# A change to a kernel

A Trainium2 kernel in Tile for eight cores. Each change is traced through the code before it is run; then its result is given, and at the end why.

## The inputs

From the reference program:

~~~python
kernel_name = 'mk_early_fusion_d1_tok_img1024_r4_550f61'
~~~

The reference program's inputs, by name, type and shape, before any split over the cores:

~~~text
x: bfloat16 [16, 3, 256, 256]
txt: bfloat16 [16, 128, 256]
L0_tok_scharr: bfloat16 [2, 1, 3, 3]
L0_attn_qkv_w: bfloat16 [768, 256]
L0_attn_qkv_b: bfloat16 [768]
L0_attn_proj_w: bfloat16 [256, 256]
L0_attn_proj_b: bfloat16 [256]
L0_ffn_gate_w: bfloat16 [8, 256]
L0_ffn_gate_b: bfloat16 [8]
L0_ffn_w1: bfloat16 [8, 256, 352]
L0_ffn_b1: bfloat16 [8, 352]
L0_ffn_w3: bfloat16 [8, 256, 352]
L0_ffn_b3: bfloat16 [8, 352]
L0_ffn_w2: bfloat16 [8, 352, 256]
L0_ffn_b2: bfloat16 [8, 256]
L0_ffn_sw1: bfloat16 [256, 352]
L0_ffn_sb1: bfloat16 [352]
L0_ffn_sw3: bfloat16 [256, 352]
L0_ffn_sb3: bfloat16 [352]
L0_ffn_sw2: bfloat16 [352, 256]
L0_ffn_sb2: bfloat16 [256]
~~~

## The kernel

This version passes the check below.

~~~python
from contextlib import nullcontext
import math
import numpy as np
import ml_dtypes
import concourse.bass as bass
from concourse import mybir
from concourse.replica_groups import get_cc_xor_peer_info
from concourse.dve_ops import TENSOR_TENSOR_REDUCE
BF = mybir.dt.bfloat16
F32 = mybir.dt.float32
FR = mybir.dt.float32r
F16 = mybir.dt.float16
I32 = mybir.dt.int32
U16 = mybir.dt.uint16
U32 = mybir.dt.uint32
AF = mybir.ActivationFunctionType
OP = mybir.AluOpType
AX = mybir.AxisListType
SHARD = ("core_a", "core_b", "hbm")
E, D, H, HEADS = 8, 256, 352, 16
HT = [(0, 128), (128, 128), (224, 128)]
CAP = 384
SUM_RECIP_MIN, SUM_RECIP_MAX = 1e-30, 1e25
ENGINES = (mybir.EngineType.PE, mybir.EngineType.Activation, mybir.EngineType.DVE)
SCHEDULE = """
t1 t0 t1 wa f0! f0 f0 f1 f0 f1 f0 f0 f1 wb f0 f1 f0 f0 f0 f1 f0 f0 f1 f0 f0 f1 f1 f1 f0 f1 f0
e0 f1! e0 e0 f1! f1! e0 f1! e0 e0 f1! e0 f1! e1 e1 e1 e0 e0 e1 e0 e0 e0 e1 e0 e1 e1 e1 e0 e1 e0 e1 e0 e0 e1 e1! e1! e1
"""
PITCH = 392
SPLIT = 4
ROUND16 = 1.5 * 2.0 ** 27
SLOPES = [(2.0 ** -0.5) ** k for k in range(1, 17)]
GRAY = (0.2989, 0.587, 0.114)
def input_shard_spec():
    return {"x": (SHARD, None, None, None), "txt": (SHARD, None, None)}
def _consts():
    bf = ml_dtypes.bfloat16
    p = np.arange(128)
    ident = np.eye(128, dtype=np.float32)
    eu = (p[None, :] == p[:, None] + 1).astype(np.float32)
    el = (p[None, :] == p[:, None] - 1).astype(np.float32)
    par = (p // 16) % 2
    before = (p[:, None] < p[None, :]).astype(np.float32)
    cb = np.concatenate([ident, eu, el, before, np.ones((128, 128))], axis=1).astype(bf)
    ch = np.concatenate([np.tile(p % 16, (128, 1)), np.tile(16 * np.arange(192), (128, 1))], axis=1).astype(np.float16)
    c = np.arange(192)
    rel = (p[:, None] - c[None, :]).astype(np.float32)
    ok = (rel <= 0) & (rel > -64)
    alibi = np.stack([np.where(ok, 4.0 * sl * rel, -1e30) for sl in SLOPES], axis=1).astype(bf)
    masks = np.stack([1.0 - par, par], axis=1).astype(np.float32)
    low = (p[:, None] % 16 == p[None, :] % 16).astype(np.float32)
    high = 1.0 * (p[:, None] // 16 == np.arange(8)[None, :])
    tok = (p[:, None] + 128 * np.arange(3)[None, :])
    base = np.tile(CAP * np.arange(8), (128, 1))
    iota8 = np.tile(np.arange(8), (128, 1))
    cf = np.concatenate([masks, ident, low, high, tok, base, iota8], axis=1).astype(np.float32)
    return cb, cf, ch, alibi.reshape(128, -1)
def kernel(tc, ins, outs):
    nc = tc.nc
    out = outs[0]
    cb_np, cf_np, ch_np, al_np = _consts()
    al_d = nc.inline_tensor(al_np, name="al")
    ch_d = nc.inline_tensor(ch_np, name="ch")
    cb_d = nc.inline_tensor(cb_np, name="cb")
    cf_d = nc.inline_tensor(cf_np, name="cf")
    with (
        tc.sbuf_pool(name="const", bufs=1) as cp,
        tc.sbuf_pool(name="work", bufs=2) as wp,
        tc.psum_pool(name="ps", bufs=6) as pp,
        tc.psum_pool(name="acc", bufs=1) as ap_,
    ):
        def ps(dtype=F32, cols=512):
            return pp.tile([128, cols], dtype, name="ps", tag="ps")
        half = cp.tile([128, 3], F32, name="half")
        nc.gpsimd.memset(half[:], -0.5)
        nc.scalar.preload_act_table_set("natural_log_exp_and_others")
        sc = cp.tile([128, 18], BF, name="sc")
        nc.scalar.dma_start(sc[:], ins["L0_tok_scharr"][:, :, :, :].rearrange("a b c d -> (a b c d)").partition_broadcast(128))
        cb = cp.tile([128, cb_np.shape[1]], BF, name="cbt")
        tokb = wp.tile([128, 7680], BF, name="tokb", tag="P1", bufs=1)
        xin = tokb[:, 0:3072].rearrange("p (b c n) -> p b c n", b=2, c=3)
        mats = tokb[:, 3072:7680].bitcast(FR).rearrange("p (a b n) -> p a b n", a=3, b=6)
        nc.sync.dma_start(xin[:, 0], ins["x"][0].rearrange("c (p t) w -> p c (t w)", t=2))
        nc.sync.dma_start(cb[:], cb_d[:, :])
        nc.sync.dma_start(xin[:, 1], ins["x"][1].rearrange("c (p t) w -> p c (t w)", t=2))
        cfull = cp.tile([128, cf_np.shape[1]], F32, name="cft")
        nc.scalar.dma_start(cfull[:], cf_d[:, :])
        ch = cp.tile([128, 320], F16, name="cht")
        nc.scalar.dma_start(ch[:], ch_d[:, :])
        txt = cp.tile([128, 2, 256], BF, name="txt")
        nc.sync.dma_start(txt[:], ins["txt"][:, :, :].rearrange("b p d -> p b d"))
        qkvw = cp.tile([128, 6, 256], BF, name="qkvw")
        nc.sync.dma_start(qkvw[:], ins["L0_attn_qkv_w"][:, :].rearrange("(o p) d -> p o d", p=128))
        W = cp.tile([128, HEADS, 192], BF, name="W")
        nc.sync.dma_start(W[:].rearrange("p h n -> p (h n)"), al_d[:, :])
        qkvb = cp.tile([6, 128], BF, name="qkvb")
        nc.sync.dma_start(qkvb[:], ins["L0_attn_qkv_b"][:].rearrange("(o p) -> o p", p=128))
        bvb = cp.tile([128, 256], BF, name="bvb")
        nc.sync.dma_start(bvb[:], ins["L0_attn_qkv_b"][512:768].partition_broadcast(128))
        projw = cp.tile([128, 2, 256], BF, name="projw")
        nc.sync.dma_start(projw[:], ins["L0_attn_proj_w"][:, :].rearrange("(o p) d -> p o d", p=128))
        pbb = cp.tile([128, 256], BF, name="pbb")
        nc.sync.dma_start(pbb[:], ins["L0_attn_proj_b"][:].partition_broadcast(128))
        gatew = cp.tile([8, 256], BF, name="gatew")
        nc.sync.dma_start(gatew[:], ins["L0_ffn_gate_w"][:, :])
        gbb = cp.tile([128, 8], BF, name="gbb")
        nc.sync.dma_start(gbb[:], ins["L0_ffn_gate_b"][:].partition_broadcast(128))
        bias = cp.tile([128, 352], BF, name="bias")
        nc.gpsimd.memset(bias[:], 0.0)
        nc.sync.dma_start(bias[0:8], ins["L0_ffn_b1"][:, :])
        nc.sync.dma_start(bias[8:16], ins["L0_ffn_b3"][:, :])
        nc.sync.dma_start(bias[16:17], ins["L0_ffn_sb1"][:].unsqueeze(0))
        nc.sync.dma_start(bias[17:18], ins["L0_ffn_sb3"][:].unsqueeze(0))
        b2a = cp.tile([9, 256], BF, name="b2a")
        nc.sync.dma_start(b2a[0:8], ins["L0_ffn_b2"][:, :])
        nc.sync.dma_start(b2a[8:9], ins["L0_ffn_sb2"][:].unsqueeze(0))
        w1 = cp.tile([128, 9, 2, 352], BF, name="w1")
        w3 = cp.tile([128, 9, 2, 352], BF, name="w3")
        w2 = cp.tile([128, 9, 3, 256], BF, name="w2")
        nc.sync.dma_start(w1[:, 8], ins["L0_ffn_sw1"][:, :].rearrange("(c p) h -> p c h", p=128))
        nc.sync.dma_start(w3[:, 8], ins["L0_ffn_sw3"][:, :].rearrange("(c p) h -> p c h", p=128))
        nc.sync.dma_start(w2[:, 8, 0:2], ins["L0_ffn_sw2"][0:256, :].rearrange("(c p) d -> p c d", p=128))
        nc.gpsimd.memset(w2[0:32, :, 2], 0.0)
        nc.sync.dma_start(w2[32:128, 8, 2], ins["L0_ffn_sw2"][256:352, :])
        for e0 in range(0, 8, 2):
            nc.sync.dma_start(w1[:, e0:e0 + 2], ins["L0_ffn_w1"][e0:e0 + 2].rearrange("e (c p) h -> p e c h", p=128))
            nc.sync.dma_start(w3[:, e0:e0 + 2], ins["L0_ffn_w3"][e0:e0 + 2].rearrange("e (c p) h -> p e c h", p=128))
            for e in (e0, e0 + 1):
                nc.sync.dma_start(w2[:, e, 0:2], ins["L0_ffn_w2"][e, 0:256].rearrange("(c p) d -> p c d", p=128))
            nc.sync.dma_start(w2[32:128, e0:e0 + 2, 2], ins["L0_ffn_w2"][e0:e0 + 2, 256:352].rearrange("e p d -> p e d"))
        ident, eu, el = cb[:, 0:128], cb[:, 128:256], cb[:, 256:384]
        before, ones = cb[:, 384:512], cb[:, 512:640]
        iota16, iotahi = ch[:, 0:128], ch[:, 128:320]
        cf = cfull[:]
        low, high, tok = cf[:, 130:258], cf[:, 258:266], cf[:, 266:269]
        base8, iota8 = cf[:, 269:277], cf[:, 277:285]
        msk, identf = cf[:, 0:2], cf[:, 2:130]
        s3 = cp.tile([128, 2, 3, 3], BF, name="s3")
        nc.vector.tensor_scalar(s3[:].rearrange("p a b c -> p (a b c)"), sc[:], 0.5, None, OP.mult)
        s3f = cp.tile([128, 2, 3, 3], F32, name="s3f")
        nc.vector.tensor_scalar(s3f[:].rearrange("p a b c -> p (a b c)"), sc[:], 0.5, None, OP.mult)
        tmpm = wp.tile([128, 2, 6, 128], F32, name="tmpm", tag="P0", bufs=1)
        def bm(eng, dst, m, i):
            eng.tensor_tensor(
                dst.rearrange("p (a b) m -> p a b m", a=2),
                m.unsqueeze(1).unsqueeze(1).broadcast_to([128, 2, 3, 128]),
                s3[:, :, i, :].unsqueeze(3).broadcast_to([128, 2, 3, 128]),
                OP.mult)
        def build_mats():
            for i in range(6):
                nc.scalar.activation(mats[:, 0, i], ident, AF.Copy, scale=s3f[:, i // 3, 1, i % 3:i % 3 + 1])
            bm(nc.vector, mats[:, 1], ident, 2)
            bm(nc.gpsimd, tmpm[:, 0], eu, 0)
            bm(nc.vector, mats[:, 2], ident, 0)
            bm(nc.gpsimd, tmpm[:, 1], el, 2)
            nc.vector.tensor_tensor(mats[:, 1], mats[:, 1], tmpm[:, 0], OP.add)
            nc.vector.tensor_tensor(mats[:, 2], mats[:, 2], tmpm[:, 1], OP.add)
        wT = cp.tile([128, 2, 768], BF, name="wT")
        pT = cp.tile([128, 2, 256], BF, name="pT")
        gT = cp.tile([128, 2, 8], FR, name="gT")
        qb = cp.tile([128, 6], F32, name="qb")
        bT = cp.tile([128, 3, 18], F32, name="bT")
        gray = cp.tile([128, 2, 2, 258], FR, name="gray")
        nc.gpsimd.memset(gray[:, :, :, 0:1].bitcast(F32), 0.0)
        nc.gpsimd.memset(gray[:, :, :, 257:258].bitcast(F32), 0.0)
        hres = cp.tile([128, 2, 3, 256], F32, name="hres")
        last_conv = [None]
        def tokenize(b):
            g0 = wp.tile([128, 512], F32, name="g0", bufs=1)
            nc.scalar.mul(g0[:], xin[:, b, 0], GRAY[0])
            g1 = wp.tile([128, 512], F32, name="g1", bufs=1)
            nc.vector.scalar_tensor_tensor(g1[:], xin[:, b, 1], GRAY[1], g0[:], OP.mult, OP.add)
            nc.vector.scalar_tensor_tensor(
                gray[:, b, :, 1:257], xin[:, b, 2].rearrange("p (t w) -> p t w", t=2), GRAY[2],
                g1[:].rearrange("p (t w) -> p t w", t=2), OP.mult, OP.add)
            yield
            nc.gpsimd.tensor_copy(hres[:, b, 2], txt[:, b])
            cvs = [ps(), ps()]
            for same in (True, False):
                for po in range(2):
                    pi = po if same else 1 - po
                    kind = 0 if same else 1 + po
                    for c in range(2):
                        for dj in range(3):
                            last_conv[0] = nc.tensor.matmul(cvs[po][:, c * 256:(c + 1) * 256], mats[:, kind, c * 3 + dj],
                                             gray[:, b, pi, dj:dj + 256], start=(same and c == 0 and dj == 0),
                                             stop=(not same and dj == 2), skip_group_check=True)
            for po in range(2):
                nc.vector.tensor_reduce(hres[:, b, po], cvs[po][:].rearrange("p (c w) -> p w c", c=2), AX.X, OP.add,
                                        apply_absolute_value=True)
        def layernorm(src, dst, tag):
            st = wp.tile([128, 3, 6], F32, name="st" + tag, tag="st")
            mv = wp.tile([128, 3, 2], F32, name="mv" + tag, tag="mv")
            for t_ in range(3):
                nc.vector.bn_stats(st[:, t_], src[:, t_])
                nc.vector.bn_aggr(mv[:, t_], st[:, t_])
            rs = wp.tile([128, 3], F32, name="rs" + tag, tag="rs")
            nc.gpsimd.tensor_scalar(rs[:], mv[:, :, 1], 1e-5, None, OP.add)
            nc.gpsimd.tensor_tensor(rs[:], rs[:], half[:], OP.pow)
            for t_ in range(3):
                nc.vector.tensor_scalar(dst[:, t_], src[:, t_], mv[:, t_, 0:1], rs[:, t_:t_ + 1], OP.subtract, OP.mult)
        h2 = cp.tile([128, 2, 3, 256], F32, name="h2")
        xn2T = cp.tile([128, 2, 384, 2], BF, name="xn2T")
        rwT = cp.tile([9, 2, 384], BF, name="rwT")
        nc.vector.memset(rwT[:], 1.0)
        rwk = cp.tile([128, 2, 2, 3, 2], F32, name="rwk")
        idxA = cp.tile([128, 2, 192], U16, name="idxA")
        idxB = cp.tile([128, 2, 96], U16, name="idxB")
        cnt = cp.tile([1, 2, 8], I32, name="cnt")
        last_exp = None
        halves = (1, 2)
        probs = [None, None]
        def front(b):
            nonlocal last_exp
            xn = wp.tile([128, 3, 256], BF, name="xn")
            layernorm(hres[:, b], xn, "a")
            hpb = hres[:, b]
            nc.gpsimd.tensor_tensor(hpb, hres[:, b], pbb[:].unsqueeze(1).broadcast_to([128, 3, 256]), OP.add)
            xnT = wp.tile([128, 2, 384], BF, name="xnT")
            for c in range(2):
                t = ps(BF, 1024)
                for k in range(3):
                    nc.tensor.transpose(t[:, k * 128:(k + 1) * 128], xn[:, k, c * 128:(c + 1) * 128], ident)
                nc.vector.tensor_copy(xnT[:, c, 0:256].rearrange("p (m o) -> p o m", o=2),
                                      t[:, 0:256].rearrange("p (o m) -> p o m", o=2))
                nc.scalar.copy(xnT[:, c, 256:384], t[:, 256:384])
            yield
            qT = wp.tile([128, 2, 384], BF, name="qT")
            kEO = wp.tile([128, 2, 2, 384], BF, name="kEO")
            va = wp.tile([128, 3, 16, 17], BF, name="va")
            for o in range(4):
                t = ps()
                for c in range(2):
                    nc.tensor.matmul(t[:, 0:384], wT[:, c, o * 128:(o + 1) * 128], xnT[:, c], start=(c == 0), stop=(c == 1))
                if o < 2:
                    nc.scalar.activation(qT[:, o], t[:, 0:384], AF.Identity, bias=qb[:, o:o + 1])
                else:
                    for e in range(2):
                        nc.vector.tensor_scalar(kEO[:, e, o - 2], t[:, 0:384], qb[:, o:o + 1], msk[:, e:e + 1], OP.add, OP.mult)
            P = wp.tile([128, 16, 512], BF, name="P", tag="P%d" % b, bufs=1)
            probs[b] = P
            KT = [(0, 0, 192), (128, 192, 192), (256, 384, 128)]
            for e in range(2):
                for ct in range(2):
                    yield
                    ts = [ps() for g in range(4)]
                    for g in range(4):
                        h = ct * 8 + 2 * g + e
                        nc.tensor.matmul(ts[g][:, 0:384].rearrange("p (a n) -> p a n", a=2), ident,
                                         W[:, h].unsqueeze(1).broadcast_to([128, 2, 192]), start=True, stop=False, skip_group_check=True)
                        nc.tensor.matmul(ts[g][:, 384:512], ident, W[:, h, 0:128], start=False, stop=False, skip_group_check=True)
                    for k0, col, n in KT:
                        for g in range(4):
                            r = slice(32 * g, 32 * g + 32)
                            nc.tensor.matmul(ts[g][:, col:col + n], kEO[r, e, ct, k0:k0 + 128], qT[r, ct, k0:k0 + n],
                                             start=False, stop=(col == 384), skip_group_check=True)
                    for g in range(4):
                        h = ct * 8 + 2 * g + e
                        last_exp = nc.scalar.activation(P[:, h], ts[g][:], AF.Exp, scale=0.25)
                    if e == 0 and ct == 0:
                        nc.gpsimd.memset(va[:, :, :, 16:17], 1.0)
                        for k in range(3):
                            t = ps()
                            for c in range(2):
                                nc.tensor.matmul(t[:, 0:256], xnT[:, c, k * 128:(k + 1) * 128], wT[:, c, 512:768], start=(c == 0), stop=(c == 1))
                            nc.vector.tensor_tensor(va[:, k, :, 0:16], t[:, 0:256].rearrange("p (h d) -> p h d", h=16),
                                                    bvb[:].rearrange("p (h d) -> p h d", h=16), OP.add)
            yield
            O = wp.tile([128, 6, 128], BF, name="O")
            ov = [ap_.tile([128, 512], F32, name="ov%d" % i, tag=("accA", "accB")[i]) for i in range(2)]
            def head_out(k, h, rows):
                bank = k if k < 2 else h // 8
                col = (h if k < 2 else 16 + h % 8) * 17
                return ov[bank][0:rows, col:col + 17]
            for k in range(3):
                for h in range(16):
                    nc.tensor.matmul(head_out(k, h, 128), P[:, h, KT[k][1]:KT[k][1] + 128], va[:, k, h],
                                     start=(h == 0 and k < 2), stop=(k == 0), skip_group_check=True)
            for k in range(1, 3):
                for h in range(16):
                    c0 = KT[k - 1][1] + 128
                    nc.tensor.matmul(head_out(k, h, 64), P[:, h, c0:c0 + 64], va[:, k - 1, h],
                                     start=False, stop=True, skip_group_check=True)
            rc = wp.tile([128, 2, 24], F32, name="rc")
            for i in range(2):
                o3 = ov[i][:, 0:408].rearrange("p (h d) -> p h d", h=24)
                nc.vector.reciprocal(rc[:, i], o3[:, :, 16])
                nc.vector.tensor_tensor(O[:, 3 * i:3 * i + 3].rearrange("p c (h d) -> p (c h) d", d=16), o3[:, :, 0:16],
                                        rc[:, i].unsqueeze(2).broadcast_to([128, 24, 16]), OP.mult)
            yield
            flag = in_range(rc)
            yield
            guard(flag, O, qT, kEO, va)
            yield
            OT = wp.tile([128, 2, 384], BF, name="OT")
            for c in range(2):
                t = ps(BF, 1024)
                for k in range(3):
                    nc.tensor.transpose(t[:, k * 128:(k + 1) * 128], O[:, ((0, 1), (3, 4), (2, 5))[k][c]], ident)
                nc.vector.tensor_copy(OT[:, c], t[:, 0:384])
            for k in range(3):
                t = ps()
                for c in range(2):
                    lt = OT[:, c, 256:384] if k == 2 else OT[:, c, 0:256].rearrange("p (m o) -> p o m", o=2)[:, k]
                    nc.tensor.matmul(t[:, 0:256], lt, pT[:, c], start=(c == 0), stop=(c == 1))
                nc.vector.tensor_tensor(h2[:, b, k], t[:, 0:256], hpb[:, k], OP.add)
            yield
            xn2 = wp.tile([128, 3, 256], F32, name="xn2", bufs=1)
            xn2R = wp.tile([128, 2, 384], FR, name="xn2R", bufs=1)
            layernorm(h2[:, b], xn2, "b")
            yield
            for c in range(2):
                t = ps()
                for k in range(3):
                    nc.tensor.transpose(t[:, k * 128:(k + 1) * 128], xn2[:, k, c * 128:(c + 1) * 128], identf)
                if c == 0:
                    nc.vector.tensor_copy(xn2R[:, c], t[:, 0:384])
                else:
                    nc.scalar.copy(xn2R[:, c], t[:, 0:384])
                nc.scalar.copy(xn2T[:, b, :, c], xn2R[:, c].bitcast(F32))
            yield
            t = ps()
            for k in range(3):
                for c in range(2):
                    nc.tensor.matmul(t[:, k * 8:k * 8 + 8], xn2R[:, c, k * 128:(k + 1) * 128], gT[:, c],
                                     start=(k == 0 and c == 0), stop=(c == 1), skip_group_check=True)
            lg = t[:, 0:24].rearrange("p (k e) -> p k e", k=3)
            mx = wp.tile([128, 3], F32, name="mx")
            nc.vector.tensor_reduce(mx[:], lg, AX.X, OP.max)
            sb = wp.tile([128, 3, 8], F32, name="sb")
            nc.vector.tensor_tensor(sb[:], lg, mx[:].unsqueeze(2).broadcast_to([128, 3, 8]), OP.subtract)
            last_exp = nc.scalar.activation(sb[:], sb[:], AF.Exp)
            sm = wp.tile([128, 3], F32, name="sm")
            nc.vector.tensor_reduce(sm[:], sb[:], AX.X, OP.add)
            nc.vector.reciprocal(sm[:], sm[:])
            nc.vector.tensor_tensor(sb[:], sb[:], sm[:].unsqueeze(2).broadcast_to([128, 3, 8]), OP.mult)
            bi = wp.tile([128, 3, 8], F32, name="bi")
            nc.vector.tensor_tensor(bi[:], sb[:], gbb[:].unsqueeze(1).broadcast_to([128, 3, 8]), OP.add)
            m8 = wp.tile([128, 3, 8], F32, name="m8")
            for k in range(3):
                nc.vector.max(m8[:, k], bi[:, k])
            mi = wp.tile([128, 3, 8], U32, name="mi")
            for k in range(3):
                nc.vector.max_index(mi[:, k], m8[:, k], bi[:, k])
            mf = wp.tile([128, 3, 2], F32, name="mf")
            nc.vector.tensor_copy(mf[:], mi[:, :, 0:2])
            oh = wp.tile([128, 2, 3, 8], F32, name="oh")
            nc.vector.tensor_tensor(oh[:], iota8.unsqueeze(1).unsqueeze(1).broadcast_to([128, 2, 3, 8]),
                                    mf[:].rearrange("p t k -> p k t").unsqueeze(3).broadcast_to([128, 2, 3, 8]), OP.is_equal)
            m = wp.tile([128, 3, 8], BF, name="m")
            nc.vector.tensor_tensor(m[:], oh[:, 0], oh[:, 1], OP.add)
            yield
            t = ps()
            for k in range(3):
                nc.tensor.matmul(t[:, k * 8:k * 8 + 8], before, m[:, k], start=(k == 0), stop=(k == 0), skip_group_check=True)
                for kk in range(k):
                    nc.tensor.matmul(t[:, k * 8:k * 8 + 8], ones, m[:, kk], start=False, stop=(kk == k - 1), skip_group_check=True)
            for k in range(3):
                nc.tensor.matmul(t[0:1, 24:32], ones[:, 0:1], m[:, k], start=False, stop=(k == 2), skip_group_check=True)
            nc.vector.tensor_scalar(cnt[:, b], t[0:1, 24:32], 1.0, None, OP.max)
            sl8 = wp.tile([128, 3, 8], F32, name="sl8")
            nc.vector.tensor_tensor(sl8[:], t[:, 0:24].rearrange("p (k e) -> p k e", k=3), base8.unsqueeze(1).broadcast_to([128, 3, 8]), OP.add)
            slw = wp.tile([128, 2, 3, 8], F32, name="slw")
            nc.vector.tensor_tensor(slw[:], oh[:], sl8[:].unsqueeze(1).broadcast_to([128, 2, 3, 8]), OP.mult)
            slot = wp.tile([128, 6], F32, name="slot")
            nc.vector.tensor_reduce(slot[:], slw[:].rearrange("p k t e -> p (k t) e"), AX.X, OP.add)
            lo = wp.tile([128, 6], F32, name="lo")
            yield
            hi = wp.tile([128, 6], F32, name="hi")
            nc.vector.tensor_scalar(hi[:], slot[:], -7.5, ROUND16, OP.add, OP.add)
            nc.vector.tensor_scalar(hi[:], hi[:], -ROUND16, None, OP.add)
            nc.vector.tensor_tensor(lo[:], slot[:], hi[:], OP.subtract)
            L = wp.tile([128, 6, 128], F16, name="L", tag="g0", bufs=1)
            R = wp.tile([128, 6, 192], F16, name="R", bufs=1)
            for q in range(6):
                (nc.gpsimd if q > 2 else nc.vector).tensor_scalar(L[:, q], iota16, lo[:, q:q + 1], None, OP.is_equal)
                nc.vector.tensor_scalar(R[:, q], iotahi, hi[:, q:q + 1], tok[:, q % 3:q % 3 + 1], OP.is_equal, OP.mult)
            yield
            t = ps()
            for q in range(6):
                nc.tensor.matmul(t[:, 0:192], L[:, q], R[:, q], start=(q == 0), stop=(q == 5))
            nc.vector.tensor_copy(idxA[:, b], t[:, 0:192])
            nh = halves[b]
            if nh == 2:
                sl2 = wp.tile([128, 2, 6], F32, name="sl2")
                nc.vector.scalar_tensor_tensor(sl2[:, 0], slot[:], float(SPLIT * CAP), slot[:], OP.is_lt, OP.mult)
                nc.vector.tensor_scalar(sl2[:, 1], slot[:], -float(SPLIT * CAP), 0.0, OP.add, OP.max)
                sl = sl2[:].rearrange("p a q -> p (a q)")
            else:
                sl = slot[:]
            dB = wp.tile([128, 12, 8], F32, name="dB", bufs=1)
            nc.vector.tensor_tensor(dB[:, 0:6 * nh], high.unsqueeze(1).broadcast_to([128, 6 * nh, 8]),
                                    sl.unsqueeze(2).broadcast_to([128, 6 * nh, 8]), OP.mult)
            t = ps()
            nc.tensor.matmul(t[:, 0:48 * nh], low, dB[:, 0:6 * nh].rearrange("p q n -> p (q n)"), start=True, stop=True)
            nc.scalar.copy(idxB[:, b, 0:48 * nh], t[:, 0:48 * nh])
            rwo = wp.tile([128, 2, 3, 8], F32, name="rwo")
            nc.vector.tensor_tensor(rwo[:], oh[:], sb[:].unsqueeze(1).broadcast_to([128, 2, 3, 8]), OP.mult)
            for g, es in enumerate((slice(0, 8),) if nh == 1 else (slice(0, SPLIT), slice(SPLIT, 8))):
                nc.vector.tensor_reduce(rwk[:, b].rearrange("p k t g -> p (k t) g")[:, :, g], rwo[:].rearrange("p k t e -> p (k t) e")[:, :, es], AX.X, OP.add)
            rw = wp.tile([128, 3, 8], BF, name="rw")
            nc.vector.tensor_tensor(rw[:], rwo[:, 0], rwo[:, 1], OP.add)
            t = ps(BF, 1024)
            for k in range(3):
                nc.tensor.transpose(t[0:8, k * 128:(k + 1) * 128], rw[:, k], ident)
            nc.vector.tensor_copy(rwT[0:8, b], t[0:8, 0:384])
        def in_range(rc):
            r = rc[:].rearrange("p a h -> p (a h)")
            ge = wp.tile([128, 48], F32, name="ge")
            nc.vector.tensor_scalar(ge[:], r, SUM_RECIP_MIN, None, OP.is_ge)
            ok = wp.tile([128, 48], BF, name="ok")
            nc.vector.scalar_tensor_tensor(ok[:], r, SUM_RECIP_MAX, ge[:], OP.is_le, OP.mult)
            t = ps()
            nc.tensor.matmul(t[0:1, 0:48], ones[:, 0:1], ok[:], start=True, stop=True)
            flag = wp.tile([1, 1], I32, name="flag")
            with nc.allow_low_precision("counts up to 6144 are exact"):
                nc.vector.tensor_reduce(flag[:], t[0:1, 0:48], AX.X, OP.add)
            return flag
        def guard(flag, O, qT, kEO, va):
            good = nc.values_load(flag[0:1, 0:1], min_val=0, max_val=48 * 128)
            with tc.If(good < 48 * 128):
                with tc.For_i(0, 2) as ct, tc.For_i(0, 8) as hm:
                    h = ct * 8 + hm
                    Wh = W[:, bass.ds(h, 1)].rearrange("p a n -> p (a n)")
                    qh = wp.tile([128, 384], BF, name="qh", bufs=1)
                    kf = wp.tile([128, 384], BF, name="kf", bufs=1)
                    nc.vector.tensor_scalar(qh[:], qT[:, bass.ds(ct, 1)].rearrange("p a n -> p (a n)"), high[:, bass.ds(hm, 1)], None, OP.mult)
                    nc.vector.tensor_tensor(kf[:], kEO[:, 0, bass.ds(ct, 1)].rearrange("p a n -> p (a n)"),
                                            kEO[:, 1, bass.ds(ct, 1)].rearrange("p a n -> p (a n)"), OP.add)
                    for k in range(3):
                        sc_ = ps()
                        lo_ = 128 if k == 0 else 0
                        nc.tensor.matmul(sc_[:, 128:256], Wh[:, 0:128], ident, start=True, stop=False, skip_group_check=True)
                        nc.tensor.matmul(sc_[:, 128:256], qh[:, k * 128:(k + 1) * 128], kf[:, k * 128:(k + 1) * 128],
                                         start=False, stop=True, skip_group_check=True)
                        st = wp.tile([128, 256], F32, name="st_", bufs=1)
                        if k > 0:
                            nc.tensor.matmul(sc_[0:64, 0:128], Wh[:, 128:192], ident, start=False, stop=False, skip_group_check=True)
                            nc.tensor.matmul(sc_[0:64, 0:128], qh[:, k * 128:k * 128 + 64], kf[:, (k - 1) * 128:k * 128],
                                             start=False, stop=True, skip_group_check=True)
                            nc.vector.memset(st[:, 0:128], -1e30)
                            nc.vector.tensor_copy(st[0:64, 0:128], sc_[0:64, 0:128])
                        nc.vector.tensor_copy(st[:, 128:256], sc_[:, 128:256])
                        mm = wp.tile([128, 2], F32, name="mm")
                        nc.vector.tensor_reduce(mm[:, 0:1], st[:, lo_:256], AX.X, OP.max)
                        nc.vector.tensor_scalar(mm[:, 0:1], mm[:, 0:1], -0.25, None, OP.mult)
                        pq = wp.tile([128, 2, 256], BF, name="pq", bufs=1)
                        nc.scalar.activation(pq[:, 0, lo_:256], st[:, lo_:256], AF.Exp, bias=mm[:, 0:1], scale=0.25)
                        tp = ps(BF, 1024)
                        for i in range(lo_ // 128, 2):
                            nc.tensor.transpose(tp[:, i * 128:(i + 1) * 128], pq[:, 0, i * 128:(i + 1) * 128], ident)
                        nc.vector.tensor_copy(pq[:, 1, lo_:256], tp[:, lo_:256])
                        ov = ps()
                        for i in range(lo_ // 128, 2):
                            nc.tensor.matmul(ov[:, 0:17], pq[:, 1, i * 128:(i + 1) * 128],
                                             va[:, k - 1 + i, bass.ds(h, 1)].rearrange("p a n -> p (a n)"),
                                             start=(i == lo_ // 128), stop=(i == 1))
                        nc.vector.reciprocal(mm[:, 1:2], ov[:, 16:17])
                        blk = ct * 3 + 2 if k == 2 else ct + 3 * k
                        nc.vector.tensor_scalar(O[:, bass.ds(blk, 1), bass.ds(hm * 16, 16)].rearrange("p a n -> p (a n)"),
                                                ov[:, 0:16], mm[:, 1:2], None, OP.mult)
        def weights_a():
            after = mybir.DependencyInfo(mybir.DependencyClass.NoSync, mybir.DependencyReason.DATA)
            for c in range(2):
                t = ps(BF, 1024)
                for o in range(6):
                    tr = nc.tensor.transpose(t[:, o * 128:(o + 1) * 128], qkvw[:, o, c * 128:(c + 1) * 128], ident)
                    tc.add_manual_dep(tr.ins, last_conv[0].ins.name, after, reason="edges first")
                nc.scalar.copy(wT[:, c], t[:, 0:768])
            t = ps(BF, 1024)
            tr = nc.tensor.transpose(t[:, 16:22], qkvb[:, :], ident[0:6, 0:6])
            tc.add_manual_dep(tr.ins, last_conv[0].ins.name, after, reason="edges first")
            nc.scalar.copy(qb[:], t[:, 16:22])
        def weights_b():
            t = ps(BF, 1024)
            for c in range(2):
                for o in range(2):
                    nc.tensor.transpose(t[:, c * 256 + o * 128:c * 256 + (o + 1) * 128], projw[:, o, c * 128:(c + 1) * 128], ident)
            nc.scalar.copy(pT[:].rearrange("p c o -> p (c o)"), t[:, 0:512])
            t = ps(BF, 1024)
            for c in range(2):
                nc.tensor.transpose(t[:, c * 8:(c + 1) * 8], gatew[:, c * 128:(c + 1) * 128], ident[0:8, 0:8])
            for j, (o, n) in enumerate(HT):
                nc.tensor.transpose(t[0:n, 32 + 18 * j:50 + 18 * j], bias[0:18, o:o + n], ident[0:18, 0:18])
            nc.vector.tensor_copy(gT[:].rearrange("p c e -> p (c e)"), t[:, 0:16])
            nc.vector.tensor_copy(bT[:].rearrange("p c e -> p (c e)"), t[:, 32:86])
        def once(f):
            f()
            yield
        wa, wb = once(weights_a), once(weights_b)
        def step(g, n=1):
            for _ in range(n):
                next(g, None)
        every = cp.tile([128, 8, 2, 768], BF, name="every")
        mine = cp.tile([128, 2, 768], BF, name="mine")
        outv = out[:, :, :].rearrange("(r b) n d -> b r n d", b=2)
        def send(cc, b, sem, ks):
            cols = slice(ks[0] * 256, (ks[-1] + 1) * 256)
            total = sum(bin(get_cc_xor_peer_info(q, q).peer_dma_mask).count("1") for q in range(8))
            for arm in tc.SwitchCoreId([mybir.EngineType.Pool, mybir.EngineType.SP], n=128):
                r = arm.logical % 8
                peer = get_cc_xor_peer_info(arm.logical, r)
                cc.remote_dma(every[:, r, b, cols], mine[:, b, cols], remote_sem=cc.sems[sem], pid=peer.peer_pid,
                              routing_id=peer.peer_routing_id, dma_engine_mask=peer.peer_dma_mask)
                if r == 0:
                    cc.wait_inc(cc.sems[sem], total, acquire=[every[:, :, b, cols]])
                    if len(ks) == 3:
                        nc.sync.dma_start(outv[b][:, 0:256].rearrange("r (p t) d -> p r (t d)", t=2), every[:, :, b, 0:512])
                    for k in ks[-1:]:
                        rows = outv[b][:, 256:384] if k == 2 else outv[b][:, 0:256].rearrange("r (p t) d -> r t p d", t=2)[:, k]
                        nc.sync.dma_start(rows.rearrange("r p d -> p r d"), every[:, :, b, k * 256:(k + 1) * 256])
        first_silu = 0
        with tc.collective(replica_groups=[list(range(8))], shared_outs=[every[:]], sems=4) as cc:
            regs = {}
            for eng, nm in ((nc.tensor, "pe"), (nc.scalar, "act"), (nc.vector, "dve")):
                regs[nm] = [eng.alloc_register("cnt_%s%d" % (nm, i)) for i in range(8)]
            def ffn(b):
                nonlocal first_silu
                us = []
                for j, (o, n) in enumerate(HT):
                    if j > 0:
                        yield
                    A1, A3 = ps(), ps()
                    for A, w in ((A3, w3), (A1, w1)):
                        for c in range(2):
                            nc.tensor.matmul(A[:, 0:384], w[:, 8, c, o:o + n], xn2T[:, b, :, c], start=(c == 0), stop=(c == 1))
                    u = wp.tile([128, 384], BF, name="us", bufs=6)
                    nc.scalar.activation(u[:], A3[:, 0:384], AF.Identity, bias=bT[:, j, 17:18])
                    nc.vector.scalar_tensor_tensor(u[:], A1[:, 0:384], bT[:, j, 16:17], u[:], OP.add, OP.mult)
                    us.append(u)
                yield
                def shared_out():
                    nonlocal first_silu
                    for u in us:
                        si = nc.scalar.activation(u[:], u[:], AF.Silu)
                        if first_silu < 3:
                            first_silu += 1
                            tc.add_manual_dep(si.ins, last_exp.ins.name, mybir.DependencyInfo(mybir.DependencyClass.NoSync, mybir.DependencyReason.DATA), reason="table order")
                    accA = ap_.tile([128, 512], F32, name="accA", tag="accA")
                    accB = ap_.tile([128, 512], F32, name="accB", tag="accB")
                    acc = [accA[:, 0:256], accA[:, 256:512], accB[:, 0:256]]
                    for k in range(3):
                        nc.tensor.matmul(acc[k], rwT[:, b, k * 128:(k + 1) * 128], b2a[:], start=(k != 1), stop=False, skip_group_check=True)
                    for j, u in enumerate(us):
                        for k in range(3):
                            nc.tensor.matmul(acc[k], u[:, k * 128:(k + 1) * 128], w2[:, 8, j], start=False, stop=(j == 2), skip_group_check=True)
                    for k in range(3):
                        nc.vector.tensor_tensor(h2[:, b, k], acc[k], h2[:, b, k], OP.add)
                if b == 1:
                    shared_out()
                    yield
                shp = {}
                def load_counts(e0, e1):
                    for eng, nm, pats in ((nc.tensor, "pe", (0, 1, 2)), (nc.scalar, "act", (1, 2, 3)), (nc.vector, "dve", (1,))):
                        rg = regs[nm][e0:e1]
                        eng.reg_load(rg, cnt[0:1, b, e0:e1])
                        vals = [eng.snap(r, min_val=1, max_val=CAP) for r in rg]
                        for pi, pat in enumerate(pats):
                            for i in range(0, e1 - e0, 4):
                                sh = [eng.shape_register(8 * pi + e0 + i + x) for x in range(4)]
                                eng.move_shape(sh, [[(PITCH, 3), (1, v)] if pat == 3 else [(pat, v)] for v in vals[i:i + 4]])
                                for x in range(4):
                                    shp[nm, pat, e0 + i + x] = sh[x]
                oeT = probs[b][:].rearrange("p h n -> p (h n)")[:, 0:8 * CAP * 2].rearrange("p (e n c) -> p e n c", e=8, c=2)
                xgs = []
                def fetch(e):
                    xg = wp.tile([128, CAP, 2], BF, name="xg", bufs=4)
                    nc.gpsimd.indirect_copy(xg[:].rearrange("p n c -> p (n c)").bitcast(F32), xn2T[:, b].rearrange("p n c -> p (n c)").bitcast(F32), idxA[:, b, e * 24:(e + 1) * 24], True)
                    xgs.append(xg)
                def up(e):
                    for i in range(3 if e == 0 else 1):
                        if e + (0 if e == 0 else 2) + i < 8:
                            fetch(e + (0 if e == 0 else 2) + i)
                    xg = xgs[e]
                    pe0, pe1, pe2 = (shp["pe", i, e] for i in range(3))
                    ac1, ac2, ac3 = (shp["act", i, e] for i in (1, 2, 3))
                    dv1 = shp["dve", 1, e]
                    u1 = wp.tile([128, 3, PITCH], BF, name="u1", bufs=2)
                    u3 = wp.tile([128, 3, PITCH], BF, name="u3", bufs=2)
                    for j, (o, n) in enumerate(HT):
                        A1, A3 = ps(), ps()
                        for A, w, r in ((A3, w3, None), (A1, w1, e)):
                            if r is not None:
                                nc.tensor.matmul(A[:, 0:CAP].shape_from_register(pe1), bias[:, o:o + n],
                                                 ident[:, r:r + 1].broadcast_to([128, CAP]).shape_from_register(pe0), start=True, stop=False)
                            for c in range(2):
                                nc.tensor.matmul(A[:, 0:CAP].shape_from_register(pe1), w[:, e, c, o:o + n],
                                                 xg[:, :, c].shape_from_register(pe2), start=(r is None and c == 0), stop=(c == 1))
                        nc.scalar.activation(u3[:, j, 0:CAP].shape_from_register(ac1), A3[:, 0:CAP].shape_from_register(ac1), AF.Identity, bias=bT[:, j, 8 + e:9 + e])
                        nc.vector.custom_op(TENSOR_TENSOR_REDUCE, out=u3[:, j, 0:CAP].shape_from_register(dv1), in0=A1[:, 0:CAP].shape_from_register(dv1),
                                            in1=u3[:, j, 0:CAP].shape_from_register(dv1), s1=1.0)
                    nc.scalar.activation(u1[:, :, 0:CAP].shape_from_register(ac3), u3[:, :, 0:CAP].shape_from_register(ac3), AF.Silu)
                    return u1
                def down(e, u1):
                    pe1 = shp["pe", 1, e]
                    ac1, ac2 = shp["act", 1, e], shp["act", 2, e]
                    for c in range(2):
                        Dn = ap_.tile([128, 512], F32, name="Dn", tag=("accA", "accB")[c])
                        for j in range(3):
                            nc.tensor.matmul(Dn[:, 0:CAP].shape_from_register(pe1), w2[:, e, j, c * 128:(c + 1) * 128],
                                             u1[:, j, 0:CAP].shape_from_register(pe1), start=(j == 0), stop=(j == 2))
                        nc.scalar.activation(oeT[:, e, :, c].shape_from_register(ac2), Dn[:, 0:CAP].shape_from_register(ac1), AF.Copy)
                def gather(half):
                    es = slice(0, 8) if halves[b] == 1 else (slice(0, SPLIT), slice(SPLIT, 8))[half]
                    cg = wp.tile([128, 2, 384, 2], BF, name="cg", tag="xn")
                    nc.gpsimd.indirect_copy(cg[:].rearrange("p q n c -> p (q n c)").bitcast(F32),
                                            oeT[:, es].rearrange("p e n c -> p (e n c)").bitcast(F32),
                                            idxB[:, b, 48 * half:48 * half + 48], True)
                    return cg
                def combine(half, cg):
                    final = half == halves[b] - 1
                    for k in range(3):
                        t = ps(BF, 1024)
                        for q in range(2):
                            for c in range(2):
                                nc.tensor.transpose(t[:, q * 256 + c * 128:q * 256 + (c + 1) * 128], cg[:, q, k * 128:(k + 1) * 128, c], ident)
                        for q in range(2):
                            dst = mine[:, b, k * 256:(k + 1) * 256] if final and q else h2[:, b, k]
                            nc.vector.scalar_tensor_tensor(dst, t[:, q * 256:(q + 1) * 256], rwk[:, b, q, k, half:half + 1], h2[:, b, k], OP.mult, OP.add)
                        if b == 0:
                            if k < 2:
                                yield
                        elif final:
                            send(cc, b, 1 + k, (k,))
                prev = cg = None
                for e in range(8):
                    if b == 0 and e == 0:
                        load_counts(0, 8)
                    if b == 1 and e % 4 == 0:
                        load_counts(e, e + 4)
                    cur = up(e)
                    if prev is not None:
                        down(e - 1, prev)
                    if e == 7 and b == 1:
                        cg = gather(0)
                    prev = cur
                    yield
                    if b == 0 and e == 0:
                        shared_out()
                        yield
                down(7, prev)
                yield
                last = gather(halves[b] - 1)
                if b == 1:
                    yield from combine(0, cg)
                else:
                    yield
                yield from combine(halves[b] - 1, last)
                if b == 0:
                    send(cc, b, 0, (0, 1, 2))
            t0, t1, f0, f1, e0, e1 = tokenize(0), tokenize(1), front(0), front(1), ffn(0), ffn(1)
            step(t0)
            build_mats()
            for g in SCHEDULE.split():
                with tc.high_priority() if g[2:] else nullcontext():
                    step({"t0": t0, "t1": t1, "f0": f0, "f1": f1, "e0": e0, "e1": e1, "wa": wa, "wb": wb}[g[:2]])
            for g in (t0, t1, f0, f1, e0, e1):
                assert next(g, None) is None and g.gi_frame is None
~~~

## The check

Each version is built for the chip and then run in the instruction-level simulator with its race detector on. The run must end, and the outputs must be finite and agree with the reference within bounds. A version can fail by a data race, a semaphore race, a deadlock, NaN or inf, wrong values, a read of memory that it has not written, or a refusal by the build. The simulator fills memory that was never written with NaN and refuses most reads of bytes that still belong to an earlier tile. Tile gives a tile its slot at its first write; tiles of one tag take their slots in the order in which the code first writes them, while other ready work may be reordered; a deadlock over slots is found when the kernel is built. The race detector takes semaphore waits and drains, with what follows from them, as order. Queue order serves between TensorE's matmuls and transposes, except in the row-tile case below; on another engine it does not order a compute instruction's write after an earlier compute instruction's read, whatever the distance. It also counts as data races, when nothing orders them, two engines on one PSUM bank and 32-partition quadrant, reads included; two matmuls from different row tiles of one tiling mode into one bank and quadrant; and two Pool instructions in which different Q7 cores both read or both write the same 16 partitions, the cores being counted from each operand's start partition. A wait on an engine's compute instruction covers its earlier compute instructions. Most reads of SBUF or PSUM bytes last written under another tensor's name are refused, padding included.

## Change 1, to the kernel above

~~~diff
--- before.py
+++ after.py
@@ -23,8 +23,8 @@
 SUM_RECIP_MIN, SUM_RECIP_MAX = 1e-30, 1e25
 ENGINES = (mybir.EngineType.PE, mybir.EngineType.Activation, mybir.EngineType.DVE)
 SCHEDULE = """
-t1 t0 t1 wa f0! f0 f0 f1 f0 f1 f0 f0 f1 wb f0 f1 f0 f0 f0 f1 f0 f0 f1 f0 f0 f1 f1 f1 f0 f1 f0
-e0 f1! e0 e0 f1! f1! e0 f1! e0 e0 f1! e0 f1! e1 e1 e1 e0 e0 e1 e0 e0 e0 e1 e0 e1 e1 e1 e0 e1 e0 e1 e0 e0 e1 e1! e1! e1
+t1 t0 t1 wa f0! t1 f0 f0 f1 f0 f1 f0 f0 f1 wb f0 f1 f0 f0 f0 f1 f0 f0 f1 f0 f0 f1 f1 f1 f0 f1 f0
+e0 f1! e0 e0 e0 e0 f1! e0 f1! e0 f1! f1! e0 f1! e0 e1 e1 e1 e0 e1 e0 e0 e1 e0 e1 e1 e1 e0 e1 e0 e1 e0 e0 e1 e1! e1! e1
 """
 PITCH = 392
 SPLIT = 4
@@ -73,6 +73,8 @@
             return pp.tile([128, cols], dtype, name="ps", tag="ps")
         half = cp.tile([128, 3], F32, name="half")
         nc.gpsimd.memset(half[:], -0.5)
+        euler = cp.tile([128, 3], F32, name="euler")
+        nc.gpsimd.memset(euler[:], math.e)
         nc.scalar.preload_act_table_set("natural_log_exp_and_others")
         sc = cp.tile([128, 18], BF, name="sc")
         nc.scalar.dma_start(sc[:], ins["L0_tok_scharr"][:, :, :, :].rearrange("a b c d -> (a b c d)").partition_broadcast(128))
@@ -185,6 +187,8 @@
                             last_conv[0] = nc.tensor.matmul(cvs[po][:, c * 256:(c + 1) * 256], mats[:, kind, c * 3 + dj],
                                              gray[:, b, pi, dj:dj + 256], start=(same and c == 0 and dj == 0),
                                              stop=(not same and dj == 2), skip_group_check=True)
+            if b == 1:
+                yield
             for po in range(2):
                 nc.vector.tensor_reduce(hres[:, b, po], cvs[po][:].rearrange("p (c w) -> p w c", c=2), AX.X, OP.add,
                                         apply_absolute_value=True)
@@ -228,20 +232,22 @@
             qT = wp.tile([128, 2, 384], BF, name="qT")
             kEO = wp.tile([128, 2, 2, 384], BF, name="kEO")
             va = wp.tile([128, 3, 16, 17], BF, name="va")
-            for o in range(4):
-                t = ps()
-                for c in range(2):
-                    nc.tensor.matmul(t[:, 0:384], wT[:, c, o * 128:(o + 1) * 128], xnT[:, c], start=(c == 0), stop=(c == 1))
-                if o < 2:
-                    nc.scalar.activation(qT[:, o], t[:, 0:384], AF.Identity, bias=qb[:, o:o + 1])
-                else:
-                    for e in range(2):
-                        nc.vector.tensor_scalar(kEO[:, e, o - 2], t[:, 0:384], qb[:, o:o + 1], msk[:, e:e + 1], OP.add, OP.mult)
+            def qk(os):
+                for o in os:
+                    t = ps()
+                    for c in range(2):
+                        nc.tensor.matmul(t[:, 0:384], wT[:, c, o * 128:(o + 1) * 128], xnT[:, c], start=(c == 0), stop=(c == 1))
+                    if o < 2:
+                        nc.scalar.activation(qT[:, o], t[:, 0:384], AF.Identity, bias=qb[:, o:o + 1])
+                    else:
+                        for e in range(2):
+                            nc.vector.tensor_scalar(kEO[:, e, o - 2], t[:, 0:384], qb[:, o:o + 1], msk[:, e:e + 1], OP.add, OP.mult)
+            qk((0, 2))
             P = wp.tile([128, 16, 512], BF, name="P", tag="P%d" % b, bufs=1)
             probs[b] = P
             KT = [(0, 0, 192), (128, 192, 192), (256, 384, 128)]
-            for e in range(2):
-                for ct in range(2):
+            for ct in range(2):
+                for e in range(2):
                     yield
                     ts = [ps() for g in range(4)]
                     for g in range(4):
@@ -258,6 +264,7 @@
                         h = ct * 8 + 2 * g + e
                         last_exp = nc.scalar.activation(P[:, h], ts[g][:], AF.Exp, scale=0.25)
                     if e == 0 and ct == 0:
+                        qk((1, 3))
                         nc.gpsimd.memset(va[:, :, :, 16:17], 1.0)
                         for k in range(3):
                             t = ps()
@@ -329,7 +336,10 @@
             nc.vector.tensor_reduce(mx[:], lg, AX.X, OP.max)
             sb = wp.tile([128, 3, 8], F32, name="sb")
             nc.vector.tensor_tensor(sb[:], lg, mx[:].unsqueeze(2).broadcast_to([128, 3, 8]), OP.subtract)
-            last_exp = nc.scalar.activation(sb[:], sb[:], AF.Exp)
+            if b == 0:
+                last_exp = nc.scalar.activation(sb[:], sb[:], AF.Exp)
+            else:
+                nc.gpsimd.tensor_tensor(sb[:], euler[:].unsqueeze(2).broadcast_to([128, 3, 8]), sb[:], OP.pow)
             sm = wp.tile([128, 3], F32, name="sm")
             nc.vector.tensor_reduce(sm[:], sb[:], AX.X, OP.add)
             nc.vector.reciprocal(sm[:], sm[:])
~~~

### Trace

1. The hunks in order.
 - SCHEDULE: one extra `t1`, and `e0`/`f1!` rearranged in the second line. This touches the trace order of tags `ps`, `accA`, `accB`, `xg`, `u1`, `u3` and the shape registers.
 - New const tile `euler` [128,3] F32, set by a Pool memset to `math.e`.
 - `tokenize(1)` yields between its convolutions and its `tensor_reduce`, so two `ps` tiles live across other steps.
 - The q/k projection becomes `qk(os)`, called with (0,2) and later (1,3). The attention loop becomes ct outer, e inner.
 - `front(1)` replaces the ScalarE Exp by a Pool `pow` on `sb`, and `last_exp` is not updated there.

2. Are the generators exhausted exactly?
 - `t1` now has two yields and so three steps; the string has t1 three times. `t0` has the initial step plus one.
 - `front` yields 1 (xnT) + 4 (loop) + 10 later = 15, so 16 steps. f0 appears 16 times in line one. f1 appears 10 times there and 6 times as `f1!`, total 16.
 - `ffn(0)`: 3 + 8 + 1 + 1 + 1 + 2 = 16 yields, 17 steps. The string has e0 9 times before the first e1 and 8 after: 17.
 - `ffn(1)`: 3 + 1 + 8 + 1 = 13 yields, since `combine` yields nothing at b = 1; 14 steps, and e1 occurs 14 times.
 The closing assert holds.

3. Does the longer life of the conv banks lock the `ps` tag (6 buffers)? First-write order is cvs of b=0 (2), cvs of b=1 (2), `wa` (3), first f0 step (2). Even under strict rotation, f0's second transpose bank would land on the slot of b=1's first cvs and wait for its `tensor_reduce`. That reduce needs only b=1's convolutions, written earlier, and writes `hres[:, 1, po]`; nothing in f0's first step feeds it. It is ready work and may go ahead, even though f0 is traced first with high priority. `wa` frees its banks by ScalarE copies, and its manual dependency names `last_conv[0]`, b=1's last matmul, as before. No cycle forms.

4. Does anything read `hres[:, 1]` before the moved reduce? f1's first step comes after `t1 f0 f0`, so the third t1 step is traced earlier. f0 reads only b=0. Tile then orders the read after the write. Closed.

5. Are q/k slices written before they are read?
 - `qk((0, 2))` writes `qT[:, 0]` and, with o - 2 = 0, `kEO[:, 0, 0]` and `kEO[:, 1, 0]`.
 - Trip (ct=0, e=0) reads `kEO[r, 0, 0]`, `qT[r, 0]`. Then `qk((1, 3))` writes `qT[:, 1]`, `kEO[:, 0:2, 1]`.
 - Trip (ct=0, e=1) needs ct 0 only. Trips with ct=1 come after.
 - The loop variables inside `qk` are its own locals, so the outer `e` tested in the loop is not overwritten.
 - h = ct*8 + 2g + e still covers 0..15 once, and `va` is still built at e == 0 and ct == 0, the first trip.
 `guard` reads the full qT and kEO later. Closed.

6. Does `qk((1, 3))` after four held `ts` tiles starve `ps`? The four Exps are traced before it and read complete banks. Each `t` is evacuated by ScalarE or VectorE before the next needs the slot. No held bank waits on a later tile.

7. Is the Pool pow legal and right? Operands are `euler` broadcast to [128,3,8] and `sb`, both SBUF F32. The Trainium skill bars GpSimd from PSUM; neither operand is there, because VectorE's subtract already moved `lg - mx` into `sb`. Operand order follows `rs pow half`: base in0, exponent in1, thus e^(lg - mx). Exponents are at most 0, so values lie in [0,1] with at least one equal to 1; the sum is at least 1 and its reciprocal finite. The rounding of e in float32 shifts results by a relative amount near 3e-8 per unit of exponent, far below what the gate needs except at exact near-ties.

8. Who orders `euler` and `sb`? `euler` is wholly written by the memset before use. `sb` is written by VectorE, then rewritten in place by Pool, then read by VectorE; these cross engines, so Tile emits waits. All Pool operands start at partition 0, so core k stays on 16k..16k+15. The skill's warning about consecutive Pool instructions concerns a different core's partitions, which does not arise.

9. Can b=1's counts overwrite shape registers still needed by b=0? Register `8 * pi + e` is common to both. e0's step 4 is load plus up(0), 5 is shared_out, 6 up(1)/down(0), 9 up(4)/down(3), 12 up(7)/down(6), 13 down(7). e1's step 5 loads 0..3 and step 9 loads 4..7. In the new order, e1's fifth step follows e0's steps 10, 11, 12, so experts 0..3 are past down. e1's ninth follows e0's 14, past down(7). The trace order keeps each reuse behind its last use.

10. Do e0's earlier steps need anything from f1? `xn2T[:, 0]`, `idxA[:, 0]`, `cnt[:, 0]`, `rwT[:, 0]` come from f0, finished in line one. f1's `ov` on accA/accB is step 7, in line one, before e0's shared_out. f1's remaining steps use `ps` only within a step and their own half of each buffer. `xg` has 4 buffers with at most three pending; e0's up(7) is traced before e1's first fetches. `u1` with 2 buffers: e1's up(0) comes after down(6), while expert 7 holds the other slot, freed by step 13 before e1's sixth step. Closed.

11. Is `last_exp` set when e0's shared_out reads it? It holds f0's softmax Exp, step 13 of f0, traced after f1's attention Exps. The edge points backward, so no cycle.

12. Space: `euler` adds 12 bytes before padding; PSUM pools are unchanged. This growth is small.

13. Weighing: no fault stands. The riskiest access is b=1's reuse of shape registers against the shifted e0 steps, closed by `if b == 1 and e % 4 == 0:` lying behind e0's down(3) and down(7). The Pool pow is next, closed by its SBUF operands and non-positive exponents. The forecast is a pass.

Verdict before the run: it passes the check (chance of passing: 87 in 100).

### Result

The version was refused by the build.

~~~text
ValueError: Not enough space for pool "work" with 99.25 kb per partition, max_allocated=0 in MemoryType.SB. There was 99.21875 kb per partition left
Pool allocated at kernel.py:77
~~~

## Trying a fix

The fault is in step 12, which calls `euler`'s growth small. Its 12 bytes pad to 32 per partition in pool `const`, exactly the 0.03125 kb between the 99.25 kb that `work` needs and the 99.21875 kb left. `half` has room in its padding for both constants.

~~~diff
--- before.py
+++ after.py
@@ -72,8 +72,7 @@
         def ps(dtype=F32, cols=512):
             return pp.tile([128, cols], dtype, name="ps", tag="ps")
-        half = cp.tile([128, 3], F32, name="half")
-        nc.gpsimd.memset(half[:], -0.5)
-        euler = cp.tile([128, 3], F32, name="euler")
-        nc.gpsimd.memset(euler[:], math.e)
+        half = cp.tile([128, 6], F32, name="half")
+        nc.gpsimd.memset(half[:, 0:3], -0.5)
+        nc.gpsimd.memset(half[:, 3:6], math.e)
         nc.scalar.preload_act_table_set("natural_log_exp_and_others")
         sc = cp.tile([128, 18], BF, name="sc")
@@ -201,5 +200,5 @@
             rs = wp.tile([128, 3], F32, name="rs" + tag, tag="rs")
             nc.gpsimd.tensor_scalar(rs[:], mv[:, :, 1], 1e-5, None, OP.add)
-            nc.gpsimd.tensor_tensor(rs[:], rs[:], half[:], OP.pow)
+            nc.gpsimd.tensor_tensor(rs[:], rs[:], half[:, 0:3], OP.pow)
             for t_ in range(3):
                 nc.vector.tensor_scalar(dst[:, t_], src[:, t_], mv[:, t_, 0:1], rs[:, t_:t_ + 1], OP.subtract, OP.mult)
@@ -340,5 +339,5 @@
                 last_exp = nc.scalar.activation(sb[:], sb[:], AF.Exp)
             else:
-                nc.gpsimd.tensor_tensor(sb[:], euler[:].unsqueeze(2).broadcast_to([128, 3, 8]), sb[:], OP.pow)
+                nc.gpsimd.tensor_tensor(sb[:], half[:, 3:6].unsqueeze(2).broadcast_to([128, 3, 8]), sb[:], OP.pow)
             sm = wp.tile([128, 3], F32, name="sm")
             nc.vector.tensor_reduce(sm[:], sb[:], AX.X, OP.add)
~~~

Six float32 values take 24 bytes and fit the same 32-byte block that `half` already used, so `const` returns to its former size and `work` gets its 99.25 kb. The slices are disjoint, both are written in full, and every operand still starts at partition 0. The remaining risk is a fault that the space error hid: slot order of the `ps` tag around the held convolution banks, or the values of the Pool `pow`. Both traced clean. Chance of passing: 85 in 100.

The patched version was refused by the build.

~~~text
[INTERNAL_ERROR] [NCC_INLA001] Unhandled exception with message: === BIR verification failed ===
Reason: Instruction output is consumed by FP32r matmult I-228 but is not rounded to FP32r
Instruction: I-114
Opcode: DMACopy
Instruction Source: (DMACopy: I-114)Source Kernel "test_kernel:timed_kernel"File "kernel.py",line 84
~~~

### A second try, on top of the first

The first try's space cause held: the message of pool `work` is gone, and a second refusal that it hid now shows. Line 84 is `nc.sync.dma_start(xin[:, 0], ...)`, the DMACopy I-114. `xin` is bfloat16 elements 0 to 3071 of `tokb`; `mats`, elements 3072 to 7679 of the same tile, is read as FP32r by the convolutions. Counted from I-114, I-228 is likely one of those of b = 0. The byte ranges do not overlap, so the verifier likely ties the unrounded copy to the matmul through the shared tile; why the kernel before the change did not show it is not printed. A repair must keep plain DMA output out of any FP32r operand's tensor. `h2` has exactly the 6144 bytes of `xin` and is idle until after tokenizing, which costs no space.

~~~diff
--- before.py
+++ after.py
@@ -79,7 +79,7 @@
         nc.scalar.dma_start(sc[:], ins["L0_tok_scharr"][:, :, :, :].rearrange("a b c d -> (a b c d)").partition_broadcast(128))
         cb = cp.tile([128, cb_np.shape[1]], BF, name="cbt")
-        tokb = wp.tile([128, 7680], BF, name="tokb", tag="P1", bufs=1)
-        xin = tokb[:, 0:3072].rearrange("p (b c n) -> p b c n", b=2, c=3)
-        mats = tokb[:, 3072:7680].bitcast(FR).rearrange("p (a b n) -> p a b n", a=3, b=6)
+        h2 = cp.tile([128, 2, 3, 256], F32, name="h2")
+        xin = h2[:].rearrange("p b c n -> p (b c n)").bitcast(BF).rearrange("p (b c n) -> p b c n", b=2, c=3)
+        mats = wp.tile([128, 3, 6, 128], FR, name="mats", tag="P1", bufs=1)
         nc.sync.dma_start(xin[:, 0], ins["x"][0].rearrange("c (p t) w -> p c (t w)", t=2))
         nc.sync.dma_start(cb[:], cb_d[:, :])
@@ -203,5 +203,4 @@
             for t_ in range(3):
                 nc.vector.tensor_scalar(dst[:, t_], src[:, t_], mv[:, t_, 0:1], rs[:, t_:t_ + 1], OP.subtract, OP.mult)
-        h2 = cp.tile([128, 2, 3, 256], F32, name="h2")
         xn2T = cp.tile([128, 2, 384, 2], BF, name="xn2T")
         rwT = cp.tile([9, 2, 384], BF, name="rwT")
~~~

No FP32r matmul reads `h2`, and every writer of `mats` now writes FP32r, so the copy of line 84 has no such consumer. The pools keep their sizes: `P1` is still set by `P`, 16384 bytes. Each write to `h2` is traced after both images' reads of `xin`, so Tile orders it. The risk is that the verifier's link is another one, or that it next names a different writer. Chance of passing: 66 in 100.

The patched version passed the check.

The run confirms that the version builds and passes; it was not run on a chip. It cures the space fault and keeps the whole change. That moving `xin` into `h2` answered the FP32r refusal by its cause is a guess at the verifier's rule. "A repair must keep plain DMA output out of any FP32r operand's tensor" is false as a rule: the kernel before the change shares `tokb` and passes.

## Why change 1 failed

The deciding rule for space is the builder's check that a pool fits what the pools before it left; its numbers come from the message. What protected these lines before is that "const" took 111,200 bytes and "work" 101,632, by the printed shapes padded to 32 bytes. Together they filled the 212,832 bytes available, with no byte to spare.

The FP32r refusal is the verifier's rule that what an FP32r matmul consumes must be rounded to FP32r, as its message says. By bytes the code shows no breach: `xin` and `mats` held disjoint parts of `tokb`, and every writer of `mats` wrote through an FR view. Neither the change nor the first patch altered those lines. So the runs show that the refusal went after the move, but not why it came; that the change's order set it off is not proven. By the printed lines no unrounded bytes reached an FP32r matmul, so the second patch may only quiet the verifier; the cure of the space fault is the first patch's.

On a chip. The build refuses this version, so no program exists and nothing reaches a chip.

The trace in hindsight. Step 12 went wrong: "`euler` adds 12 bytes before padding; PSUM pools are unchanged. This growth is small." It assumed spare space without forming a total, and left the padding unapplied.

The printed shapes allow the sum of 212,832 bytes, against 212,992 for the about 208 KiB that the Trainium skill's SBUF page calls usable. A total only 160 bytes under an approximate limit makes any new tile suspect. The exact limit comes only from the message.

The recounts in steps 2 and 9 hold against the code. The new order, the split q/k projection and the Pool `pow` stay in the patched version, which passes, so none of them is a fault under the check. Step 13 therefore ranked the wrong places as riskiest. The FP32r refusal could not be foreseen from the printed lines.

To carry over. When a change adds an SBUF tile, even of 12 bytes, pad it to 32 bytes and total the pools before calling the growth small. In a kernel that fills SBUF, look for existing padding that can hold the new constant. When a refusal names lines that already passed unchanged, a patch that makes it go away does not prove its cause.
